# A change to a kernel

A Trainium2 kernel in Tile. Each change is traced through the code before it is run; then its result is given, and at the end why.

## The inputs

From the reference program:

~~~python
kernel_name = 'mk_sandwich_d1_jaxref_r4_d6f964'
~~~

The reference program's inputs, by name, type and shape:

~~~text
L0_attn_x: float32 [4, 1024, 256]
L0_attn_ln1_g: float32 [256]
L0_attn_ln1_b: float32 [256]
L0_attn_wq: float32 [256, 256]
L0_attn_wk: float32 [256, 256]
L0_attn_wv: float32 [256, 256]
L0_attn_wo: float32 [256, 256]
L0_attn_bo: float32 [256]
L0_attn_ln2_g: float32 [256]
L0_attn_ln2_b: float32 [256]
L0_attn_w_ff1: float32 [256, 1024]
L0_attn_b_ff1: float32 [1024]
L0_attn_w_ff2: float32 [1024, 256]
L0_attn_b_ff2: float32 [256]
L0_attn_w_d: float32 [256, 256]
L0_attn_b_d: float32 [256]
L0_ffn_norm_w: float32 [256]
L0_ffn_w1: float32 [1024, 256]
L0_ffn_w3: float32 [1024, 256]
L0_ffn_w2: float32 [256, 1024]
L0_ffn_gate_w: float32 [8, 256]
L0_ffn_a1: float32 [8, 16, 256]
L0_ffn_b1: float32 [8, 1024, 16]
L0_ffn_a3: float32 [8, 16, 256]
L0_ffn_b3: float32 [8, 1024, 16]
L0_ffn_a2: float32 [8, 16, 1024]
L0_ffn_b2: float32 [8, 256, 16]
~~~

## The kernel

This version passes the check below.

~~~python
from contextlib import ExitStack
import concourse.bass as bass
import concourse.tile as tile
from concourse import mybir
from concourse.masks import make_identity
from concourse._compat import with_exitstack
F32 = mybir.dt.float32
U32 = mybir.dt.uint32
AF = mybir.ActivationFunctionType
ALU = mybir.AluOpType
AX = mybir.AxisListType
P = 128
D = 256
DC = D // P
HEADS, DH = 4, 64
FF = 1024
FC = FF // P
E, R = 8, 16
SCALING = 2.0
QK_SCALE = DH ** -0.25
NB, NTOK = 4, 1024
TB = 4
BLK = TB * P
BPB = NTOK // BLK
NBLK = NB * BPB
V_LN1G, V_LN1B, V_LN2G, V_LN2B, V_BFF2, V_NORM, V_BFF1 = 0, 2, 4, 6, 8, 10, 12
@with_exitstack
def sandwich_kernel(
    ctx: ExitStack,
    tc: tile.TileContext,
    x: bass.AP,
    vecs: bass.AP,
    wqv: bass.AP,
    wk: bass.AP,
    wo: bass.AP,
    bo: bass.AP,
    wff1: bass.AP,
    wff2: bass.AP,
    wd: bass.AP,
    bd: bass.AP,
    a13: bass.AP,
    gate: bass.AP,
    w1: bass.AP,
    w3: bass.AP,
    b1: bass.AP,
    b3: bass.AP,
    a2: bass.AP,
    w2: bass.AP,
    b2: bass.AP,
    out: bass.AP,
):
    nc = tc.nc
    PSUM = bass.MemoryType.PSUM
    wp = ctx.enter_context(tc.tile_pool(name="wp", bufs=1))
    sm = ctx.enter_context(tc.tile_pool(name="sm", bufs=2))
    xp = ctx.enter_context(tc.tile_pool(name="xp", bufs=4))
    bp = ctx.enter_context(tc.tile_pool(name="bp", bufs=1))
    big = ctx.enter_context(tc.tile_pool(name="big", bufs=2))
    qp = ctx.enter_context(tc.tile_pool(name="qp", bufs=2))
    mp1 = ctx.enter_context(tc.tile_pool(name="mp1", bufs=1))
    mp2 = ctx.enter_context(tc.tile_pool(name="mp2", bufs=2))
    ps = ctx.enter_context(tc.tile_pool(name="ps", bufs=2, space=PSUM))
    phh = ctx.enter_context(tc.tile_pool(name="phh", bufs=2, space=PSUM))
    pyy = ctx.enter_context(tc.tile_pool(name="pyy", bufs=1, space=PSUM))
    ident = wp.tile([P, P], F32, tag="ident", name="ident")
    make_identity(nc, ident)
    ones = wp.tile([P, P], F32, tag="ones", name="ones")
    nc.gpsimd.memset(ones, 1.0)
    neghalf = wp.tile([P, 2 * TB], F32, tag="neghalf", name="neghalf")
    nc.gpsimd.memset(neghalf, -0.5)
    eidx = wp.tile([P, E, R], F32, tag="eidx", name="eidx")
    for e in range(E):
        nc.gpsimd.memset(eidx[:, e, :], float(e))
    eidx_f = eidx.rearrange("p e r -> p (e r)")
    cbds = []
    for c in range(DC):
        t = wp.tile([P, P], F32, tag=f"cbd{c}", name=f"cbd{c}")
        nc.gpsimd.memset(t, 0.0)
        cbds.append(t)
    xts = {}
    def tokens(ap, i):
        return ap[i * BLK : (i + 1) * BLK, :].rearrange("(p t) d -> p t d", t=TB)
    def load_x(i):
        xt = xp.tile([P, TB, D], F32, tag="x", name=f"x_{i}")
        nc.sync.dma_start(out=xt, in_=tokens(x, i))
        xts[i] = xt
    def load_w(eng, src, shape, name, pattern=None, **kw):
        t = wp.tile(shape, F32, tag=name, name=name)
        eng.dma_start(out=t, in_=src.rearrange(pattern, **kw) if pattern else src)
        return t
    load_x(0)
    vec = load_w(nc.scalar, vecs, [P, 20], "vec")
    wqv_s = load_w(nc.scalar, wqv, [P, DC, 2 * D], "wqv_s", "(c p) f -> p c f", p=P)
    load_x(1)
    wk_s = load_w(nc.scalar, wk, [P, DC, D], "wk_s", "(c p) f -> p c f", p=P)
    wo_s = load_w(nc.scalar, wo, [P, DC, D], "wo_s", "(c p) f -> p c f", p=P)
    bo_s = load_w(nc.scalar, bo.partition_broadcast(P), [P, D], "bo_s")
    wff2_s = mp1.tile([P, FC, D], F32, tag="actA", name="wff2_s")
    nc.sync.dma_start(out=wff2_s, in_=wff2.rearrange("(c p) f -> p c f", p=P))
    wd_s = load_w(nc.sync, wd, [P, DC, D], "wd_s", "(c p) f -> p c f", p=P)
    bd_s = load_w(nc.sync, bd.partition_broadcast(P), [P, D], "bd_s")
    wff1_s = load_w(nc.sync, wff1, [P, DC, FF], "wff1_s", "(c p) f -> p c f", p=P)
    a13_s = load_w(nc.sync, a13, [P, DC, D], "a13_s", "(c p) f -> p c f", p=P)
    gate_s = load_w(nc.sync, gate, [P, DC, E], "gate_s", "(c p) f -> p c f", p=P)
    w1_s = load_w(nc.sync, w1, [P, DC, FF], "w1_s", "(c p) f -> p c f", p=P)
    b1_s = load_w(nc.sync, b1, [P, FF], "b1_s")
    w3_s = load_w(nc.sync, w3, [P, DC, FF], "w3_s", "(c p) f -> p c f", p=P)
    b3_s = load_w(nc.sync, b3, [P, FF], "b3_s")
    a2_s = load_w(nc.sync, a2, [P, FC, P], "a2_s", "(c p) f -> p c f", p=P)
    w2_s = load_w(nc.sync, w2, [P, FC, D], "w2_s", "(c p) f -> p c f", p=P)
    b2_s = load_w(nc.sync, b2, [P, D], "b2_s")
    def psum(name):
        return ps.tile([P, BLK], F32, tag="ps", name=name)
    def blk(shape, tag, name):
        return bp.tile(shape, F32, tag=tag, name=name)
    def small(shape, tag, name, bufs=None):
        return sm.tile(shape, F32, tag=tag, name=name, **({"bufs": bufs} if bufs else {}))
    pe = [0.0]
    def mm(out_, lhsT, rhs, start, stop, **kw):
        pe[0] += 4 * max(rhs.shape[-1], 64)
        nc.tensor.matmul(out_, lhsT=lhsT, rhs=rhs, start=start, stop=stop, **kw)
    def flip(out_, in_):
        pe[0] += 2 * P
        nc.tensor.transpose(out_, in_, ident)
    def vcol(v, c):
        return vec[:, v + c : v + c + 1]
    def stats(t, name, bufs=2):
        st = small([P, TB, 6], "st", f"st_{name}")
        mv = small([P, TB, 2], "mv" if bufs == 2 else "mvl", f"mv_{name}", bufs)
        for j in range(TB):
            nc.vector.bn_stats(out=st[:, j, :], in_=t[:, j, :])
            nc.vector.bn_aggr(out=mv[:, j, :], in_=st[:, j, :])
        return mv
    def rsqrt(mv, eps, name):
        a = small([P, TB], "rsa", f"rsa_{name}", 4)
        r = small([P, TB], "rs", f"rs_{name}", 4)
        nc.vector.tensor_scalar(a, mv[:, :, 1], eps, None, ALU.add)
        nc.gpsimd.tensor_tensor(r, a, neghalf[:, 0:TB], ALU.pow)
        return a, r
    def rsqrt2(mv, eps, eps2, name, tag):
        a = small([P, 2, TB], "r2a", f"r2a_{name}", 4)
        q = small([P, TB], "r2q", f"r2q_{name}", 4)
        r = small([P, 2, TB], tag, f"r2_{name}", 6)
        nc.vector.tensor_scalar(a[:, 0, :], mv[:, :, 1], eps, None, ALU.add)
        nc.vector.reciprocal(q, a[:, 0, :])
        nc.vector.tensor_tensor(q, q, mv[:, :, 1], ALU.mult)
        nc.vector.tensor_scalar(a[:, 1, :], q, eps2, None, ALU.add)
        nc.gpsimd.tensor_tensor(
            r.rearrange("p a t -> p (a t)"), a.rearrange("p a t -> p (a t)"), neghalf, ALU.pow
        )
        nc.vector.tensor_tensor(r[:, 1, :], r[:, 1, :], r[:, 0, :], ALU.mult)
        return r
    def normalize(dst, src, mv, r):
        for j in range(TB):
            nc.vector.tensor_scalar(
                dst[:, j, :], src[:, j, :], mv[:, j, 0:1], r[:, j : j + 1],
                ALU.subtract, ALU.mult,
            )
    def transposed(src, name, evacuate):
        for c in range(DC):
            pt = psum(f"pt_{name}_{c}")
            for j in range(TB):
                flip(pt[:, j * P : (j + 1) * P], src[:, j, c * P : (c + 1) * P])
            evacuate(c, pt)
            yield 1.2 * c
    wff2d_s = wp.tile([P, FC, D], F32, tag="wff2d", name="wff2d")
    bff1_s = wp.tile([P, FC], F32, tag="bff1", name="bff1")
    cs_s = wp.tile([P, D], F32, tag="cs", name="cs")
    def prepare_attn():
        bv = small([P, DC], "bv", "bv", 1)
        pv = psum("pv")
        for v in range(DC):
            for c in range(DC):
                mm(pv[:, v : v + 1], wqv_s[:, c, D + v * P : D + (v + 1) * P], vcol(V_LN1B, c),
                   c == 0, c == DC - 1)
        nc.vector.tensor_copy(bv, pv[:, 0:DC])
        pw = psum("pw")
        for v in range(DC):
            mm(pw[:, 0:D], bv[:, v : v + 1].to_broadcast([P, P]), wo_s[:, v, :], v == 0, v == DC - 1)
        nc.vector.tensor_tensor(bo_s, bo_s, pw[:, 0:D], ALU.add)
        for c in range(DC):
            nc.vector.tensor_scalar(
                wqv_s[:, c, D : 2 * D], wqv_s[:, c, D : 2 * D], vcol(V_LN1G, c), None, ALU.mult
            )
        yield 0.0
    def prepare_ff():
        wff2T = mp1.tile([P, DC, FF], F32, tag="actB", name="wff2T")
        for c in range(DC):
            for h in range(2):
                pt = psum(f"pwt_{c}_{h}")
                for j in range(4):
                    flip(pt[:, j * P : (j + 1) * P], wff2_s[:, h * 4 + j, c * P : (c + 1) * P])
                nc.scalar.copy(wff2T[:, c, h * BLK : (h + 1) * BLK], pt)
                yield 0.5
        for f in range(0, FC, 2):
            pw = psum(f"pwd_{f}")
            for k in range(2):
                for c in range(DC):
                    mm(pw[:, k * D : (k + 1) * D], wff2T[:, c, (f + k) * P : (f + k + 1) * P],
                       wd_s[:, c, :], c == 0, c == DC - 1)
            nc.vector.tensor_copy(
                wff2d_s[:, f : f + 2, :].rearrange("p f d -> p (f d)"), pw
            )
            yield (lambda: 0 in asked) if f == 2 else 0.0
        pw = psum("pbd")
        for c in range(DC):
            mm(pw[:, 0:D], vcol(V_BFF2, c).to_broadcast([P, P]), wd_s[:, c, :], c == 0, c == DC - 1)
        nc.vector.tensor_tensor(bd_s, bd_s, pw[:, 0:D], ALU.add)
        pw = psum("pcs")
        for c in range(DC):
            mm(pw[:, 0:D], ones, wd_s[:, c, :], c == 0, c == DC - 1)
        nc.vector.tensor_copy(cs_s, pw[:, 0:D])
        yield 0.0
        pw = psum("pbf")
        for f in range(FC):
            for c in range(DC):
                mm(pw[:, f : f + 1], wff1_s[:, c, f * P : (f + 1) * P], vcol(V_LN2B, c),
                   c == 0, c == DC - 1)
        nc.vector.tensor_tensor(bff1_s, vec[:, V_BFF1 : V_BFF1 + FC], pw[:, 0:FC], ALU.add)
        for c in range(DC):
            nc.vector.tensor_scalar(
                wff1_s[:, c, :], wff1_s[:, c, :], vcol(V_LN2G, c), None, ALU.mult
            )
        yield 0.0
    qTs, norms, mixes, asked = {}, {}, {}, set()
    def front(b):
        z_t = big.tile([P, BPB * TB, D], F32, tag="big", name=f"z_{b}")
        k_t = big.tile([P, DC, NTOK], F32, tag="big", name=f"k_{b}")
        kmax = small([P, DC, BPB], "kmax", f"kmax_{b}")
        for h in range(BPB):
            i = b * BPB + h
            if i not in xts:
                load_x(i)
            mv = stats(xts[i], f"x{i}", 5)
            r = rsqrt2(mv, 1e-5, 1e-5, f"x{i}", "r2x")
            norms[i] = (mv, r)
            normalize(z_t[:, h * TB : (h + 1) * TB, :], xts[i], mv, r[:, 1, :])
        yield 9.0
        q_ts = []
        for h in range(BPB):
            i = b * BPB + h
            hT = blk([P, DC, BLK], "hT", f"hT_{i}")
            def to_h(c, pt):
                nc.scalar.activation(
                    hT[:, c, :], pt, AF.Identity, bias=vcol(V_LN1B, c), scale=vcol(V_LN1G, c)
                )
            yield from transposed(z_t[:, h * TB : (h + 1) * TB, :], f"h{i}", to_h)
            q_t = blk([P, TB, D], f"q{h}", f"q_{i}")
            q_ts.append(q_t)
            for jj in range(0, TB, 2):
                pq = psum(f"pq_{i}_{jj}")
                for j in (jj, jj + 1):
                    for c in range(DC):
                        mm(pq[:, (j - jj) * D : (j - jj + 1) * D], hT[:, c, j * P : (j + 1) * P],
                           wqv_s[:, c, 0:D], c == 0, c == DC - 1)
                q4 = pq.rearrange("p (h d) -> p h d", d=DH)
                qmax = small([P, 2 * HEADS], "qmax", f"qmax_{i}_{jj}")
                nc.vector.tensor_reduce(qmax, q4, AX.X, ALU.max)
                nc.vector.tensor_tensor(
                    q_t[:, jj : jj + 2, :].rearrange("p t (h d) -> p (t h) d", h=HEADS), q4,
                    qmax.unsqueeze(2).to_broadcast([P, 2 * HEADS, DH]), ALU.subtract,
                )
                yield 0.0
            for c in range(DC):
                pk = psum(f"pk_{i}_{c}")
                for cc in range(DC):
                    mm(pk, wk_s[:, cc, c * P : (c + 1) * P], hT[:, cc, :], cc == 0, cc == DC - 1)
                nc.vector.tensor_reduce(kmax[:, c, h : h + 1], pk, AX.X, ALU.max)
                nc.scalar.copy(k_t[:, c, h * BLK : (h + 1) * BLK], pk)
                yield 0.0
            qf = q_t.rearrange("p t d -> p (t d)")
            nc.scalar.activation(qf, qf, AF.Exp, scale=QK_SCALE)
            q16 = q_t.rearrange("p t (h d) -> p (t h) d", h=HEADS)
            qsum = small([P, TB * HEADS], "qsum", f"qsum_{i}")
            nc.vector.tensor_reduce(qsum, q16, AX.X, ALU.add)
            nc.vector.reciprocal(qsum, qsum)
            nc.vector.tensor_tensor(
                q16, q16, qsum.unsqueeze(2).to_broadcast([P, TB * HEADS, DH]), ALU.mult
            )
        asked.add(b)
        yield 1.5
        kbias = small([P, DC], "kbias", f"kbias_{b}")
        nc.vector.tensor_reduce(kbias, kmax, AX.X, ALU.max)
        nc.vector.tensor_scalar(kbias, kbias, -QK_SCALE, None, ALU.mult)
        ksum = small([P, DC], "ksum", f"ksum_{b}")
        for c in range(DC):
            nc.scalar.activation(
                k_t[:, c, :], k_t[:, c, :], AF.Exp, bias=kbias[:, c : c + 1],
                scale=QK_SCALE, accum_out=ksum[:, c : c + 1],
            )
        nc.vector.reciprocal(ksum, ksum)
        for h in range(BPB):
            i = b * BPB + h
            qT = qp.tile([P, DC, BLK], F32, tag="qT", name=f"qT_{i}")
            qTs[i] = qT
            def to_q(c, pt):
                nc.scalar.copy(qT[:, c, :], pt)
            for _ in transposed(q_ts[h], f"q{i}", to_q):
                yield 3.0 if h == 0 else 0.0
        kts = []
        for h in range(BPB):
            kt = blk([P, TB, D], ("hT", "q0")[h], f"kt_{b}_{h}")
            for jj in range(0, TB, 2):
                pt = psum(f"pkt_{b}_{h}_{jj}")
                for j in (jj, jj + 1):
                    for c in range(DC):
                        flip(pt[:, (j - jj) * D + c * P : (j - jj) * D + (c + 1) * P],
                             k_t[:, c, h * BLK + j * P : h * BLK + (j + 1) * P])
                nc.scalar.copy(kt[:, jj : jj + 2, :].rearrange("p t d -> p (t d)"), pt)
                yield 0.5
            kts.append(kt)
        zk = mix = mp1.tile([P, DC, D], F32, tag="mix", name=f"mix_{b}")
        for c in range(DC):
            pz = psum(f"pz_{b}_{c}")
            for n in range(BPB * TB):
                mm(pz[:, 0:D], z_t[:, n, c * P : (c + 1) * P], kts[n // TB][:, n % TB, :],
                   n == 0, n == BPB * TB - 1)
                if n % TB == TB - 1 and n < BPB * TB - 1:
                    yield 0.0
            nc.vector.tensor_copy(zk[:, c, :], pz[:, 0:D])
            yield 1.0 * c
        pctx = psum(f"pctx_{b}")
        for c in range(DC):
            for cc in range(DC):
                mm(pctx[:, c * P : (c + 1) * P], wqv_s[:, cc, D + c * P : D + (c + 1) * P],
                   zk[:, cc, c * P : (c + 1) * P], cc == 0, cc == DC - 1)
        for c in range(DC):
            for o in (0, DH):
                nc.vector.tensor_copy(
                    cbds[c][o : o + DH, o : o + DH], pctx[o : o + DH, c * P + o : c * P + o + DH]
                )
        yield 1.6
        pmix = psum(f"pmix_{b}")
        for c in range(DC):
            mm(pmix[:, c * D : (c + 1) * D], cbds[c], wo_s[:, c, :], True, True)
        for c in range(DC):
            nc.vector.tensor_scalar(
                mix[:, c, :], pmix[:, c * D : (c + 1) * D], ksum[:, c : c + 1], None, ALU.mult
            )
        mixes[b] = mix
        yield 1.8
    begun, fed, turned, ys = set(), set(), set(), {}
    def middle(i):
        xt, qT, mix = xts[i], qTs[i], mixes[i // BPB]
        mv, r = norms[i]
        x1 = blk([P, TB, D], "q1" if i == 1 else "x1", f"x1_{i}")
        normalize(x1, xt, mv, r[:, 0, :])
        nc.gpsimd.tensor_tensor(
            x1, x1, bo_s.unsqueeze(1).to_broadcast([P, TB, D]), ALU.add
        )
        yield 0.0
        for jj in range(0, TB, 2):
            pa = psum(f"pa_{i}_{jj}")
            for j in (jj, jj + 1):
                for c in range(DC):
                    mm(pa[:, (j - jj) * D : (j - jj + 1) * D], qT[:, c, j * P : (j + 1) * P],
                       mix[:, c, :], c == 0, c == DC - 1)
            nc.vector.tensor_tensor(
                x1[:, jj : jj + 2, :].rearrange("p t d -> p (t d)"), pa,
                x1[:, jj : jj + 2, :].rearrange("p t d -> p (t d)"), ALU.add,
            )
            yield 8.0 * (jj > 0)
        mv = stats(x1, f"x1_{i}")
        a, r = rsqrt(mv, 1e-5, f"x1_{i}")
        std = small([P, TB], "std", f"std_{i}")
        nc.vector.tensor_tensor(std, a, r, ALU.mult)
        normalize(x1, x1, mv, r)
        h2T = blk([P, DC, BLK], "h2T", f"h2T_{i}")
        def to_h2(c, pt):
            nc.scalar.copy(h2T[:, c, :], pt)
        yield lambda: i != 1 or 0 in fed
        yield from transposed(x1, f"h2_{i}", to_h2)
        begun.add(i)
        yield lambda: i - 1 in fed if i else once.done
        gs = [big.tile([P, FC // 2, BLK], F32, tag="big", name=f"g_{i}_{h}") for h in range(2)]
        for f in range(FC):
            pf = psum(f"pf_{i}_{f}")
            for c in range(DC):
                mm(pf, wff1_s[:, c, f * P : (f + 1) * P], h2T[:, c, :], c == 0, c == DC - 1)
            nc.scalar.activation(
                gs[f // 4][:, f % 4, :], pf, AF.Gelu_apprx_tanh, bias=bff1_s[:, f : f + 1]
            )
            yield 0.8 * (f == FC - 1)
        yield lambda: i == 0 or i - 1 in turned
        y = blk([P, TB, D], "y", f"y_{i}")
        for j in range(TB):
            nc.vector.scalar_tensor_tensor(
                y[:, j, :], cs_s, mv[:, j, 0:1], bd_s, ALU.mult, ALU.add
            )
        yst = small([P, TB, 6], "st", f"st_y_{i}")
        ymv = small([P, TB, 2], "mv", f"mv_y_{i}")
        for j in range(TB):
            js = slice(j * P, (j + 1) * P)
            py = psum(f"py_{i}_{j}")
            for c in range(DC):
                mm(py[:, D : 2 * D], h2T[:, c, js], wd_s[:, c, :], c == 0, c == DC - 1)
            for f in range(FC):
                mm(py[:, 0:D], gs[f // 4][:, f % 4, js], wff2d_s[:, f, :], f == 0, f == FC - 1)
            nc.vector.scalar_tensor_tensor(
                y[:, j, :], py[:, D : 2 * D], std[:, j : j + 1], y[:, j, :], ALU.mult, ALU.add
            )
            nc.vector.tensor_tensor(y[:, j, :], y[:, j, :], py[:, 0:D], ALU.add)
            nc.vector.bn_stats(out=yst[:, j, :], in_=y[:, j, :])
            nc.vector.bn_aggr(out=ymv[:, j, :], in_=yst[:, j, :])
            if j < TB - 1:
                yield 0.0
        fed.add(i)
        a, r = rsqrt(ymv, 1e-5, f"y_{i}")
        normalize(y, y, ymv, r)
        nc.vector.tensor_tensor(xt, xt, y, ALU.add)
        ys[i] = y
    moe = {}
    def route(i):
        xt = xts[i]
        mv = stats(xt, f"x3_{i}")
        r = rsqrt2(mv, 1e-5, 1e-6, f"x3_{i}", "r2t")
        t = ys[i]
        normalize(t, xt, mv, r[:, 1, :])
        yield 15.0
        yield lambda: i < 2 or i - 2 in ended
        tT = mp2.tile([P, DC, BLK], F32, tag="tT", name=f"tT_{i}")
        def to_t(c, pt):
            nc.scalar.activation(tT[:, c, :], pt, AF.Copy, scale=vcol(V_NORM, c))
        yield from transposed(t, f"t{i}", to_t)
        turned.add(i)
        pl = psum(f"pl_{i}")
        for j in range(TB):
            for c in range(DC):
                mm(pl[:, j * E : (j + 1) * E], tT[:, c, j * P : (j + 1) * P], gate_s[:, c, :],
                   c == 0, c == DC - 1)
        lg = small([P, TB, E], "lg", f"lg_{i}")
        nc.vector.tensor_copy(lg.rearrange("p t e -> p (t e)"), pl[:, 0 : TB * E])
        top = small([P, TB, 8], "top", f"top_{i}")
        at = sm.tile([P, TB, 8], U32, tag="at", name=f"at_{i}")
        for j in range(TB):
            nc.vector.max(out=top[:, j, :], in_=lg[:, j, :])
            nc.vector.max_index(out=at[:, j, :], in_max=top[:, j, :], in_values=lg[:, j, :])
        atf = small([P, TB, 8], "atf", f"atf_{i}")
        nc.vector.tensor_copy(atf, at)
        ex = small([P, TB], "ex", f"ex_{i}")
        nc.vector.tensor_tensor(ex, top[:, :, 1], top[:, :, 0], ALU.subtract)
        nc.scalar.activation(ex, ex, AF.Exp)
        den = small([P, TB], "den", f"den_{i}")
        nc.vector.tensor_scalar(den, ex, 1.0, None, ALU.add)
        nc.vector.reciprocal(den, den)
        nc.vector.tensor_tensor(den, den, ex, ALU.mult)
        sels = []
        for k in range(2):
            sel = mp1.tile([P, TB, P], F32, tag=f"sel{k}", name=f"sel_{i}_{k}")
            for j in range(TB):
                nc.vector.tensor_scalar(
                    sel[:, j, :], eidx_f, atf[:, j, k : k + 1], None, ALU.is_equal
                )
            sels.append(sel)
        yield 9.0
        masks = []
        for k in range(2):
            pm = psum(f"pm{k}_{i}")
            for j in range(TB):
                flip(pm[:, j * P : (j + 1) * P], sels[k][:, j, :])
            m = mp2.tile([P, BLK], F32, tag=f"m{k}", name=f"m{k}_{i}")
            nc.scalar.activation(m, pm, AF.Copy, scale=SCALING)
            masks.append(m)
            yield 0.0
        pm = psum(f"pmw_{i}")
        for j in range(TB):
            flip(pm[:, j * P : (j + 1) * P], den[:, j : j + 1].to_broadcast([P, P]))
        wt = mp2.tile([P, BLK], F32, tag="wt", name=f"wt_{i}")
        nc.scalar.copy(wt, pm)
        dm = mp1.tile([P, BLK], F32, tag="sel0", name=f"dm_{i}")
        nc.gpsimd.tensor_tensor(dm, masks[1], masks[0], ALU.subtract)
        yield 1.5
        us = []
        for a in range(2):
            pu = psum(f"pu_{i}_{a}")
            for c in range(DC):
                mm(pu, a13_s[:, c, a * P : (a + 1) * P], tT[:, c, :], c == 0, c == DC - 1)
            u = mp2.tile([P, 2, BLK], F32, tag=f"u{a}", name=f"u{a}_{i}")
            nc.vector.tensor_tensor(u[:, 0, :], pu, masks[0], ALU.mult)
            nc.vector.tensor_tensor(u[:, 1, :], pu, dm, ALU.mult)
            us.append(u)
            yield 1.6 * a
        moe[i] = (tT, masks, wt, us)
    ended = set()
    def experts(i):
        xt = xts[i]
        tT, masks, wt, us = moe[i]
        halves = [mp1.tile([P, FC // 2, BLK], F32, tag=t, name=f"{t}_{i}") for t in ("actA", "actB")]
        py = [pyy.tile([P, BLK], F32, tag=f"pya{k}", name=f"pya{k}_{i}") for k in range(2)]
        wbs = ((w1_s, b1_s), (w3_s, b3_s))
        def banks(n):
            return [phh.tile([P, BLK], F32, tag=f"ph{a}", name=f"ph{a}_{i}_{n}") for a in range(2)]
        def base(f):
            ph = banks(f)
            for a, (w, bw) in enumerate(wbs):
                for c in range(DC):
                    mm(ph[a], w[:, c, f * P : (f + 1) * P], tT[:, c, :], c == 0, False)
            return ph
        def inner(f, k, ph):
            for a, (w, bw) in enumerate(wbs):
                mm(ph[a], bw[:, f * P : (f + 1) * P], us[a][:, k, :], False, True,
                   **({"skip_group_check": True} if k else {}))
            th = mp2.tile([P, BLK], F32, tag="th", name=f"th_{i}_{f}_{k}")
            nc.scalar.activation(th, ph[0], AF.Tanh, scale=0.5)
            nc.vector.scalar_tensor_tensor(th, th, 1.0, ph[0], ALU.add, ALU.mult)
            act = mp2.tile([P, BLK], F32, tag=f"act{k}", name=f"act{k}_{i}_{f}")
            nc.vector.tensor_tensor(act, th, ph[1], ALU.mult)
            return act
        def down(f, acts):
            for k in range(2):
                mm(py[k], a2_s[:, f, :], acts[k], f == 0, f == FC - 1)
        pend, ph = None, base(0)
        for f in range(FC):
            a0 = inner(f, 0, ph)
            nxt = base(f + 1) if f < FC - 1 else None
            yield 0.0
            a1 = inner(f, 1, ph)
            if f:
                down(f - 1, pend)
            ac = halves[f // 4][:, f % 4, :]
            nc.gpsimd.tensor_tensor(ac, a1, a0, ALU.subtract)
            nc.gpsimd.tensor_tensor(ac, ac, wt, ALU.mult)
            nc.gpsimd.tensor_tensor(ac, ac, a0, ALU.add)
            pend, ph = (a0, a1), nxt
            yield 0.0
        o = tT.rearrange("p c n -> p (c n)").rearrange("p (t d) -> p t d", d=D)
        po = banks("o")
        def share(j):
            return po[j // 2][:, j % 2 * D : (j % 2 + 1) * D]
        def up(j, f):
            mm(share(j), halves[f // 4][:, f % 4, j * P : (j + 1) * P], w2_s[:, f, :],
               j % 2 == 0 and f == 0, False, skip_group_check=True)
        def finish(jj):
            for j in (jj, jj + 1):
                mm(share(j), ym[0][:, j * P : (j + 1) * P], b2_s, False, j % 2 == 1, skip_group_check=True)
            nc.scalar.activation(
                o[:, jj : jj + 2, :].rearrange("p t d -> p (t d)"), po[jj // 2], AF.Copy, scale=0.5
            )
        def end(jj, n):
            st = small([P, TB, 6], "st", f"st_o_{i}_{jj}")
            mv = small([P, TB, 2], "mv", f"mv_o_{i}_{jj}")
            a = small([P, TB], "rsa", f"rsa_o_{i}_{jj}", 4)
            r = small([P, TB], "rs", f"rs_o_{i}_{jj}", 4)
            for j in range(n):
                nc.vector.bn_stats(out=st[:, j, :], in_=o[:, jj + j, :])
                nc.vector.bn_aggr(out=mv[:, j, :], in_=st[:, j, :])
            nc.vector.tensor_scalar(a[:, 0:n], mv[:, 0:n, 1], 1e-5, None, ALU.add)
            nc.gpsimd.tensor_tensor(r[:, 0:n], a[:, 0:n], neghalf[:, 0:n], ALU.pow)
            for j in range(n):
                nc.vector.tensor_scalar(
                    o[:, jj + j, :], o[:, jj + j, :], mv[:, j, 0:1], r[:, j : j + 1],
                    ALU.subtract, ALU.mult,
                )
            eng = nc.gpsimd if n == TB else nc.vector
            eng.tensor_tensor(xt[:, jj : jj + n, :], xt[:, jj : jj + n, :], o[:, jj : jj + n, :], ALU.add)
            nc.sync.dma_start(out=tokens(out, i)[:, jj : jj + n, :], in_=xt[:, jj : jj + n, :])
        for j in range(2):
            for f in range(FC - 1):
                up(j, f)
        yield 0.0
        down(FC - 1, pend)
        ym = [mp2.tile([P, BLK], F32, tag="th", name=f"ym{k}_{i}") for k in range(2)]
        for k in range(2):
            nc.vector.tensor_tensor(ym[k], py[k], masks[k], ALU.mult)
        nc.vector.tensor_tensor(ym[1], ym[1], ym[0], ALU.subtract)
        nc.vector.tensor_tensor(ym[1], ym[1], wt, ALU.mult)
        nc.vector.tensor_tensor(ym[0], ym[0], ym[1], ALU.add)
        for j in range(2):
            up(j, FC - 1)
        for f in range(FC):
            up(2, f)
        yield 0.0
        finish(0)
        if i == NBLK - 1:
            end(0, 2)
        for f in range(FC):
            up(3, f)
        finish(2)
        if i == NBLK - 1:
            end(2, 2)
        else:
            end(0, TB)
        ended.add(i)
    FRONT, MIDDLE, ROUTE, EXPERTS = 27.4, 35.1, 6.4, 83.6
    idle = [0.0]
    def now():
        return pe[0] / 2400.0 + idle[0]
    class Stream:
        def __init__(self, may, cost, *gs):
            self.steps = (h for g in gs for h in g())
            self.may, self.left = may, cost
            self.ready, self.done = 0.0, False
        def can(self):
            if self.done or not self.may():
                return False
            self.may = lambda: True
            return self.ready <= now()
        def step(self):
            began = now()
            h = next(self.steps, None)
            took = now() - began
            self.left -= took
            if h is None:
                self.done, self.left = True, 0.0
            elif callable(h):
                self.may = h
            else:
                self.ready = now() + h
            return took
    def always():
        return True
    with tc.manual_schedule(engines={mybir.EngineType.PE}):
        fronts = [
            Stream(lambda b=b: b == 0 or b * BPB - 1 in fed, FRONT,
                   *([prepare_attn] if b == 0 else []), lambda b=b: front(b))
            for b in range(NB)
        ]
        once = Stream(always, 0.0, prepare_ff)
        blocks = [
            Stream(lambda n=n: n // BPB in mixes and (n < 2 or n - 1 in begun), MIDDLE + ROUTE,
                   lambda n=n: middle(n), lambda n=n: route(n))
            for n in range(NBLK)
        ]
        def sides(i):
            for n in range(max(i + 1, 0), min(i + 3, NBLK)):
                if n % BPB == 0:
                    yield fronts[n // BPB]
                yield blocks[n]
            if i < 0:
                yield once
        while not blocks[0].done:
            s = next((s for s in sides(-1) if s.can()), None)
            if s:
                s.step()
            else:
                idle[0] += 0.1
        for i in range(NBLK):
            main, credit, total = Stream(always, EXPERTS, lambda: experts(i)), 0.0, EXPERTS
            while not main.done:
                s = next((s for s in sides(i) if s.can()), None) if credit >= 0.0 else None
                if s:
                    credit -= s.step()
                    continue
                rest = sum(s.left for s in fronts + blocks if not s.done)
                rate = rest / max(main.left + EXPERTS * (NBLK - 2 - i), 10.0)
                if i + 1 < NBLK:
                    rate = max(rate, sum(
                        s.left for s in [fronts[(i + 1) // BPB], blocks[i + 1]] if not s.done
                    ) / max(main.left - 20.0, 5.0))
                credit = min(credit, 3.0) + rate * main.step()
            while i + 1 < NBLK and not blocks[i + 1].done:
                s = next((s for s in sides(i) if s.can()), None)
                if s:
                    s.step()
                else:
                    idle[0] += 0.1
_VECS = ["attn_ln1_g", "attn_ln1_b", "attn_ln2_g", "attn_ln2_b", "attn_b_ff2", "ffn_norm_w", "attn_b_ff1"]
def kernel(**inputs):
    import numpy as _np
    import concourse.bacc as _bacc
    import concourse.tile as _tile
    from concourse import mybir as _mybir
    from concourse.bass_utils import run_bass_kernel_spmd as _run
    g = {n[3:]: _np.asarray(v) for n, v in inputs.items()}
    shape = g["attn_x"].shape
    laid = {
        "x": g["attn_x"].reshape(NB * NTOK, D),
        "vecs": _np.concatenate([g[n].reshape(-1, P).T for n in _VECS], axis=1),
        "wqv": _np.concatenate([g["attn_wq"], g["attn_wv"]], axis=1),
        "wk": g["attn_wk"],
        "wo": g["attn_wo"],
        "bo": g["attn_bo"],
        "wff1": g["attn_w_ff1"],
        "wff2": g["attn_w_ff2"],
        "wd": g["attn_w_d"],
        "bd": g["attn_b_d"],
        "a13": _np.concatenate([g["ffn_a1"].reshape(E * R, D), g["ffn_a3"].reshape(E * R, D)], axis=0).T,
        "gate": g["ffn_gate_w"].T,
        "w1": g["ffn_w1"].T,
        "w3": g["ffn_w3"].T,
        "b1": g["ffn_b1"].transpose(0, 2, 1).reshape(E * R, FF),
        "b3": g["ffn_b3"].transpose(0, 2, 1).reshape(E * R, FF),
        "a2": g["ffn_a2"].reshape(E * R, FF).T,
        "w2": g["ffn_w2"].T,
        "b2": g["ffn_b2"].transpose(0, 2, 1).reshape(E * R, D),
    }
    nc = _bacc.Bacc("TRN2", target_bir_lowering=False, num_devices=1)
    arrays, args = {}, []
    for name, a in laid.items():
        a = _np.ascontiguousarray(a)
        arrays[f"in_{name}_dram"] = a
        args.append(nc.dram_tensor(f"in_{name}_dram", a.shape, _mybir.dt.from_np(a.dtype), kind="ExternalInput").ap())
    args.append(nc.dram_tensor("out_0_dram", (NB * NTOK, D), F32, kind="ExternalOutput").ap())
    with _tile.TileContext(nc) as tc:
        sandwich_kernel(tc, *args)
    r = _run(nc, [arrays], core_ids=[0])
    return r.results[0]["out_0_dram"].reshape(shape)
~~~

## The check

Each version is built for the chip and then run in the instruction-level simulator with its race detector on. The run must end, and the outputs must be finite and agree with the reference within bounds. A version can fail by a data race, a semaphore race, a deadlock, NaN or inf, wrong values, a read of memory that it has not written, or a refusal by the build. The simulator fills memory that was never written with NaN and refuses most reads of bytes that still belong to an earlier tile. Tile gives a tile its slot at its first write; tiles of one tag take their slots in the order in which the code first writes them, while other ready work may be reordered; a deadlock over slots is found when the kernel is built.

## Change 1, to the kernel above

~~~diff
--- before.py
+++ after.py
@@ -497,9 +497,17 @@
                     mm(ph[a], w[:, c, f * P : (f + 1) * P], tT[:, c, :], c == 0, False)
             return ph
         def inner(f, k, ph):
-            for a, (w, bw) in enumerate(wbs):
-                mm(ph[a], bw[:, f * P : (f + 1) * P], us[a][:, k, :], False, True,
-                   **({"skip_group_check": True} if k else {}))
+            if i < NBLK - 2:
+                for a, (w, bw) in enumerate(wbs):
+                    mm(ph[a], bw[:, f * P : (f + 1) * P], us[a][:, k, :], False, True,
+                       **({"skip_group_check": True} if k else {}))
+            else:
+                for n in range(2):
+                    for r in range(2):
+                        a, rows = n ^ r, slice(64 * r, 64 * r + 64)
+                        bw = wbs[a][1]
+                        mm(ph[a], bw[rows, f * P : (f + 1) * P], us[a][rows, k, :], False, n == 1,
+                           skip_group_check=True)
             th = mp2.tile([P, BLK], F32, tag="th", name=f"th_{i}_{f}_{k}")
             nc.scalar.activation(th, ph[0], AF.Tanh, scale=0.5)
             nc.vector.scalar_tensor_tensor(th, th, 1.0, ph[0], ALU.add, ALU.mult)
~~~

### Trace

1. The diff has one hunk, in `inner(f, k, ph)`. For `i < NBLK - 2` (blocks 0 to 5, `NBLK = 8`) the old code stays. For blocks 6 and 7 each of the two 128-row matmuls becomes two 64-row matmuls, issued by loops `n`, `r`, with `a = n ^ r` and `rows = slice(64 * r, 64 * r + 64)`. It touches PSUM tiles `ph[0]`, `ph[1]` (pool `phh`, tags `ph0`, `ph1`), SBUF operands `b1_s`, `b3_s`, `us[0]`, `us[1]`, the stop flag (`n == 1`) and `skip_group_check=True`. It adds no tile, tag or explicit semaphore.

2. The loops by hand, identical for f = 0, f = 4 and f = 7, and for k = 0 and 1:
- M1: n=0, r=0: a=0, `b1_s[0:64]`, `us[0][0:64]`, into `ph[0]`, stop False.
- M2: n=0, r=1: a=1, `b3_s[64:128]`, `us[1][64:128]`, into `ph[1]`, stop False.
- M3: n=1, r=0: a=1, `b3_s[0:64]`, `us[1][0:64]`, into `ph[1]`, stop True.
- M4: n=1, r=1: a=0, `b1_s[64:128]`, `us[0][64:128]`, into `ph[0]`, stop True.
M1 and M3 use array rows 0 to 63, M2 and M4 rows 64 to 127.

3. Are the sums the same? `ph[0]` receives M1 and M4, rows 0:64 and 64:128 of `b1_s` against the same rows of `us[0]`, so all 128 contraction rows, each once. `ph[1]` receives M2 and M3, covering `b3_s` and `us[1]` the same way. The pairing of `wbs[a][1]` with `us[a]` and `ph[a]` is kept by the single index `a`. Arithmetically only the order of fp32 additions changes.

4. Are shapes and bounds legal? `lhsT` is `[64, 128]`, with columns `f * P` up to 1024 for f = 7, inside `[P, FF]`. `rhs` is `[64, 512]` out of `[P, 2, BLK]`. The output is `[128, 512]` fp32, 2048 bytes a partition, exactly one bank. Both operands start at the same partition, 0 or 64. The Trainium skill, "TensorE: Matmul & The Clock Gate", states that the row position of a tile follows the SBUF start partition of `lhsT` and `rhs`, at 0, 32, 64 or 96. Both starts are on that list, so the operands are legal. It also follows that r=0 and r=1 are different row tiles.

5. Who writes the bytes read? `b1_s` and `b3_s` are loaded whole by `load_w(nc.sync, b1, [P, FF], "b1_s")` and its twin. `u[:, 0, :]` and `u[:, 1, :]` are written on all 128 partitions in `route` by `nc.vector.tensor_tensor(u[:, 0, :], pu, masks[0], ALU.mult)` and the line after. Each half read lies inside written memory of the same tile.

6. Do the accumulate bits hold? `base(f)` opens each bank with `c == 0` as start over 128 partitions and 512 columns, which sets the bits on the whole output. All four new matmuls have start False, so they add. `nxt = base(f + 1)` takes the other slot of tags `ph0`, `ph1` (`bufs=2`), so its start clears other banks: f even uses one pair, f odd the other. M3 and M4 are the last writers of their banks and carry the stop flag. For k = 1 the group is extended after a stop, and `skip_group_check=True` is on every new matmul. What that flag checks is not printed. The written-bits give the right sums.

7. Readers on other engines. `nc.scalar.activation(th, ph[0], AF.Tanh, scale=0.5)` reads `ph[0]` after M4, and `nc.vector.tensor_tensor(act, th, ph[1], ALU.mult)` reads `ph[1]` after M3. These are same-bank pairs of two different engines within one tile, which Tile serializes. The k = 1 writes wait in the same way for the k = 0 readers: M1 for those of `ph[0]`, M2 for the VectorE read of `ph[1]`. The removed loop carried the same dependencies and no others, so the cross-engine waits are all still generated.

8. Neighbours on TensorE: can two row tiles write one bank at once? M2 (rows 64 to 127) writes `ph[1]`, and the very next instruction M3 (rows 0 to 63) writes `ph[1]` too, all 128 partitions and all 512 columns. The same TensorE page says matmuls start and end in program order, but that matmuls in different row groups run concurrently, starting a few nanoseconds apart. Program order therefore does not make M2 finish before M3 begins. The Trainium skill, "PSUM — Partial Sum Buffer", states that different row tiles may not access one bank at the same time, that software must synchronise them, and that two such writes into one bank and quadrant raised the collision error on the chip.

9. What could close it? M3 shares rows 0 to 63 with M1, so in the array it may have to follow M1, and M2, started just after M1, would end just after it. That is a matter of nanoseconds, not an ordering: nothing ties the start of M3 to the end of M2. The same holds for M1 and M4 on `ph[0]`, where M4 shares rows with M2, not with M1. Tile gives two TensorE instructions queue order only, which is enough except for different row tiles writing one bank; its remedy is a PSUM tile per row tile, and here both row tiles write the same `ph[a]`. No manual dependency, wait or 128-row instruction stands between M2 and M3 in the hunk. `tc.manual_schedule(engines={mybir.EngineType.PE})` concerns issue order, which keeps M2 and M3 adjacent. The suspicion stays open: two unordered writes into one bank.

10. When is it first met? In `experts(6)`, f = 0, k = 0, after `base(0)`: M2 against M3 on `ph1_6_0`. It recurs at each of 8 × 2 calls in blocks 6 and 7, 32 calls in all. The 128-row matmuls around the group (`base`, `down`, side streams) occupy every row, so they share rows with each half tile; `base(f + 1)` and `down` also write other banks.

11. Remaining places. `mm` adds `4 * max(rhs.shape[-1], 64)` = 2048 to `pe[0]` per call, so each `inner` adds 8192 instead of 4096. This shifts the interleaving of side streams during block 6 only, since `sides(7)` yields nothing. During block 6 the one side stream is `blocks[7]`, gated by `3 in mixes`, `6 in begun`, `6 in fed`, `6 in turned` and `5 in ended`, all met before `experts(6)` starts. `route(7)` takes the `mp2` slots last used by block 5, already finished. A slot deadlock does not arise from the shift. SBUF and PSUM totals are unchanged.

12. Weighing. Values, bounds, written bytes, bits and cross-engine waits all close. One fault remains and is present on every schedule: adjacent matmuls M2 and M3 from different row tiles accumulate into the bank of `ph[1]` with queue order alone. A refusal at build time for this pattern is possible, but no printed line shows such a check. A pass would need the intervening same-row matmul to count as ordering, which holds for neither pair directly. The forecast is a data race in the form of a PSUM bank conflict, first in block 6.

Verdict before the run: it fails with a data race (chance of passing: 30 in 100).

### Result

The version failed with a data race.

~~~text
PsumBankConflict: PSUM bank conflict (core 0): PE WRITE(ph1_6_0_4809) and the earlier PE WRITE(ph1_6_0_4809) both use PSUM bank 4, partitions 0-31, and nothing orders them: the earlier instruction is PE instruction #1896 and engine PE is only synchronized with PE instructions through #1888. PSUM collision: two Tensor Engine matmuls from different row tiles (stationary operands at SBUF partitions 64 and 0, tiling mode 64x128) write the same PSUM bank quadrant (partitions 0-127 and 0-127) without ordering. The PE array runs different row tiles of one tiling mode concurrently; on trn2 this is NRT error 1004 (PSUM_COLLISION) at 4 or more fp32 columns per matmul and silently wrong sums at 1-2 columns.
Prior Instruction I-4815 :  PE Matmult wait:S[DVE_49]>=1211 out=[dt.float32@ph1_6_0_4809_set:[[512, 128], [1, 512]]] in=[dt.float32@u1_6_4797_set+65536:[[1024, 64], [1, 512]], dt.float32@b3_s_142_set+65536:[[1024, 64], [1, 128]]] start_tensor_calc=False stop_tensor_calc=False tile_size=(64, 128) tile_position=(64, 0) 
Current Instruction I-4816 :  PE Matmult out=[dt.float32@ph1_6_0_4809_set:[[512, 128], [1, 512]]] in=[dt.float32@u1_6_4797_set:[[1024, 64], [1, 512]], dt.float32@b3_s_142_set:[[1024, 64], [1, 128]]] start_tensor_calc=False stop_tensor_calc=True tile_size=(64, 128) tile_position=(0, 0) 
~~~

## Trying a fix

Steps 8 and 9 found this fault: I-4815 (PE #1896) is M2, from partition 64, and I-4816 is M3, from partition 0, both on `ph1_6_0`. PE is synchronized only through #1888. A completion wait between the two `n` passes is needed; `phh`, `ps` and `pyy` fill all eight banks.

~~~diff
--- before.py
+++ after.py
@@ -498,4 +498,5 @@
             return ph
         def inner(f, k, ph):
+            th = mp2.tile([P, BLK], F32, tag="th", name=f"th_{i}_{f}_{k}")
             if i < NBLK - 2:
                 for a, (w, bw) in enumerate(wbs):
@@ -507,7 +508,9 @@
                         a, rows = n ^ r, slice(64 * r, 64 * r + 64)
                         bw = wbs[a][1]
-                        mm(ph[a], bw[rows, f * P : (f + 1) * P], us[a][rows, k, :], False, n == 1,
+                        mm(ph[a], bw[rows, f * P : (f + 1) * P], us[a][rows, k, :], False, True,
                            skip_group_check=True)
-            th = mp2.tile([P, BLK], F32, tag="th", name=f"th_{i}_{f}_{k}")
+                    if n == 0:
+                        for a in range(2):
+                            nc.vector.tensor_copy(th[:, a : a + 1], ph[a][:, 0:1])
             nc.scalar.activation(th, ph[0], AF.Tanh, scale=0.5)
             nc.vector.scalar_tensor_tensor(th, th, 1.0, ph[0], ALU.add, ALU.mult)
~~~

Each VectorE copy waits for the first row tile in its bank, and M3 and M4 wait for the copies, so both banks are ordered while each concurrent pair stays. Readers already order k = 0 before k = 1. The copies land in `th`, which the Tanh overwrites, so no space is added. Stops before later adds match the old k = 1 form. The risks are the earlier first write of `th` and the group rules; both look small. Chance of passing: 88 in 100.

The patched version stopped with an error in the simulator.

~~~text
RuntimeError: Attempt to read from psum tensor ph0_6_0_4808 but that data is in the middle of an accumulation group. 
~~~

### A second try, on top of the first

The first patch fell short: the race report is gone, but a group fault that the race had hidden now shows. `base(0)` opens `ph0_6_0` with checked matmuls and stop False. M1 then carries stop True, but with `skip_group_check=True`, which the change put on all four matmuls. The first read, likely the new `tensor_copy` of `ph[0][:, 0:1]`, is refused as mid-group, so a stop on a skipped matmul likely does not close a group opened by checked ones. In the old code the k = 0 matmul was checked and closed the group; only k = 1, added after the stop, skipped. The unpatched Tanh read would likely have failed too. This repair makes M1 and M2 checked for k = 0, one per bank, so both groups close before the copies. M3, M4 and all of k = 1 add to closed groups and keep the flag, as the old k = 1 did.

~~~diff
--- before.py
+++ after.py
@@ -509,5 +509,5 @@
                         bw = wbs[a][1]
                         mm(ph[a], bw[rows, f * P : (f + 1) * P], us[a][rows, k, :], False, True,
-                           skip_group_check=True)
+                           **({"skip_group_check": True} if k or n else {}))
                     if n == 0:
                         for a in range(2):
~~~

For k = 0 the checked M1 and M2 cover the same 128 by 512 outputs that `base` opened and close both groups before VectorE reads. Later adds have the old k = 1 form, and the copies still order M3 and M4. More of the group check is active than before. The risk is that the check follows row tiles separately, so that a 64-row stop does not close a 128-row group; that seems less likely. Chance of passing: 84 in 100.

The patched version passed the check.

The pass confirms the completion waits, and that checked stops on M1 and M2 let the copies read `ph`. The patch cures the fault: both 64-row pairs stay, but M2 no longer overlaps M3, and TensorE waits for two discarded VectorE copies per call. No run tested whether one copy would do. The first forecast's "Stops before later adds match the old k = 1 form" is false for k = 0, whose old stop was checked; the patched version was not run on a chip.

## Why change 1 failed

The deciding rule is in the message and in the Trainium skill, "PSUM — Partial Sum Buffer": different row tiles of one tiling mode may not write one bank quadrant at once without software ordering. Before the change each `ph[a]` took one 128-row matmul per call, so queue order sufficed.

The runs showed a second rule: a group that checked matmuls open has, in the simulator, to be closed by a checked stop before another engine reads it. A stop under `skip_group_check=True` left it open; in the old code the checked k = 0 matmul closed it.

On a chip. Unordered, such writes would likely do harm: both sources give error 1004 at 4 or more fp32 columns when they overlap, and these write 512; this kernel on a chip is not run.

The trace in hindsight. Step 8 decided the case, and step 10 named the tile. The result settles the doubts of steps 9 and 12: the build did not refuse the pattern, and the checker does not count M1's shared rows as ordering M3 after M2. The M1/M4 pair on `ph[0]` was not reached in the failing run. Step 6 left open what `skip_group_check` does, and there the second fault lay: the patched version passed once M1 and M2 were checked for k = 0. Whether the Tanh read alone would have met that fault was not run, but its bank too would have had only skipped stops, so the count of step 12, "One fault remains", most likely left this one out. Step 9 also rested on the unprinted behaviour of `tc.manual_schedule`; the message numbers M2 and M3 consecutively and shows nothing that orders them.

To carry over. When a matmul's contraction is split into slices that start at different SBUF partitions, list the row position and PSUM tile of each resulting matmul in issue order. Check that no two row tiles of one tiling mode write the same bank quadrant with queue order as their only ordering. For the simulator, check also that a group opened by checked matmuls is closed by a checked stop before it is read.
